# A change to a kernel

A Trainium2 kernel in raw Bass. Each change is traced through the code before it is run; then its result is given, and at the end why.

## The inputs

From the reference program:

~~~python
kernel_name = 'mk_adj_resnorm_d2_adj_64_5a3f1b'
~~~

The reference program's inputs, by name, type and shape:

~~~text
x: float32 [8, 3000, 64]
adj: float32 [8, 3000, 3000]
L0_gnn_kernel: float32 [4, 64, 16]
L0_gnn_attention_kernel: float32 [4, 64, 16]
L0_gnn_attention_kernel_2: float32 [4, 64, 16]
L0_gnn_bias: float32 [1, 1, 4, 16]
L1_gnn_Wm0: float32 [64, 64]
L1_gnn_Ws0: float32 [64, 64]
L1_gnn_b0: float32 [64]
L1_gnn_Wm1: float32 [64, 64]
L1_gnn_Ws1: float32 [64, 64]
L1_gnn_b1: float32 [64]
L1_gnn_Wm2: float32 [64, 64]
L1_gnn_Ws2: float32 [64, 64]
L1_gnn_b2: float32 [64]
~~~

## The kernel

This version passes the check below. Parts that the changes do not touch are left out, as marked.

~~~python
from contextlib import ExitStack
import concourse.bass as bass
from concourse import mybir
F32 = mybir.dt.float32
BF16 = mybir.dt.bfloat16
FP8 = mybir.dt.float8e4
U8 = mybir.dt.uint8
ALU = mybir.AluOpType
ACT = mybir.ActivationFunctionType
AX = mybir.AxisListType
B, N, F = 8, 3000, 64
H, D = 4, 16
HD = H * D
P = 125
T = N // P
CT = 4
C = CT * P
NC = N // C
PIECE = 2 * C
NJ = N // PIECE
BPP = PIECE // P
LAYERS = 3
PAIRS = H // 2
KS = 6 * D
KX = KS + 2
V = D + 1
# ... lines 27 to 47 stand in the diff
        def sb(name, shape, dt):
            return ctx.enter_context(nc.sbuf_tensor(name, shape, dt))
        def psum(name, shape, dt):
            return ctx.enter_context(nc.psum_tensor(name, shape, dt))
        def sem(name):
            return ctx.enter_context(nc.semaphore(name))
        AT = sb("AT", [P, T, N], U8)
        MT = sb("MT", [P, 2, T, C], BF16)
        FO = sb("FO", [KX, H, N], BF16)
        FS = sb("FS", [KS, 3, H, C], BF16)
        FQ = sb("FQ", [KX, 2, H, C], BF16)
        A32 = sb("A32", [P, 2, PIECE], F32)
        M16 = sb("M16", [P, 3, PIECE], BF16)
        E = sb("E", [128, 4, PIECE], F32)
        VA = sb("VA", [P, T, H, V], F32)
        OT = sb("OT", [128, C], F32)
        ON = sb("ON", [P, CT, H, V], F32)
        H0 = sb("H0", [P, T, HD], F32)
        ident = sb("ident", [128, 128], F32)
        ident16 = sb("ident16", [128, 128], BF16)
        cm = sb("cm", [P, H, NJ], F32)
        mx = sb("mx", [P, H], F32)
        sh = sb("sh", [P, H], F32)
        sh2 = sb("sh2", [P, H], F32)
        shift = sb("shift", [P, H, 2], BF16)
        den = sb("den", [P, CT, H], F32)
        rden = sb("rden", [P, CT, H], F32)
        wqk = sb("wqk", [F, 2 * HD], F32)
        wv = sb("wv", [F, HD], F32)
        biasb = sb("biasb", [P, HD], F32)
        HT = sb("HT", [F + 1, N], F32)
        W3 = sb("W3", [F + 1, LAYERS, 2 * F], F32)
        floor = sb("floor", [P, LAYERS], F32)
        mean = sb("mean", [P, T], F32)
        var = sb("var", [P, T], F32)
        std = sb("std", [P, T], F32)
        rstd = sb("rstd", [P, T], F32)
        work = MT[:, :, :, :].rearrange("p a t c -> p (a t c)").bitcast(F32)
        TF = T * F
        X = work[:, 0:TF].rearrange("p (t f) -> p t f", f=F)
        HC = work[:, TF:2 * TF].rearrange("p (t f) -> p t f", f=F)
        SELF = work[:, 2 * TF:3 * TF].rearrange("p (t f) -> p t f", f=F)
        TMP = work[:, 3 * TF:4 * TF].rearrange("p (t f) -> p t f", f=F)
        M3 = work[:, 4 * TF:4 * TF + T * 3 * F // 2].bitcast(BF16).rearrange("p (t c) -> p t c", c=3 * F)
        assert 4 * TF + T * 3 * F // 2 <= T * C
        free = E[:, :, :].rearrange("p s c -> p (s c)")
        xin = free[0:P, 0:2 * CT * F].rearrange("p (s t f) -> p s t f", s=2, f=F)
        at = 2 * CT * F
        xT = free[0:F, at:at + 2 * C].rearrange("p (s c) -> p s c", s=2)
        at += 2 * C
        rest = free[:, at:at + C]
        at += C
        parts = free[:, at:at + 3 * C].bitcast(BF16).rearrange("p (s a c) -> p s a c", s=2, a=3)
        assert at + 3 * C <= 4 * PIECE and 2 * HD == 128
        pA = psum("pA", [128, 2, 512], F32)
        pB = psum("pB", [128, 2, 2, 512], F32)
        pO = psum("pO", [128, 512], F32)
# ... lines 105 to 110 stand in the diff
        w_turned = sem("w_turned")
        w_placed = sem("w_placed")
        x_in = [sem("x_in0"), sem("x_in1")]
        x_turned = sem("x_turned")
        x_sb = sem("x_sb")
        proj_full = sem("proj_full")
        val_full = sem("val_full")
        high_done = sem("high_done")
        val_done = sem("val_done")
        rest_done = sem("rest_done")
        mid_done = sem("mid_done")
        parts_done = sem("parts_done")
        scr_out = [sem("scr_out0"), sem("scr_out1")]
        fo_in = sem("fo_in")
        fs_in = sem("fs_in")
        a_in = [sem("a_in0"), sem("a_in1")]
        m16_ready = sem("m16_ready")
        fq_ready = sem("fq_ready")
        sn_full = sem("sn_full")
# ... lines 130 to 137 stand in the diff
        sx_full = sem("sx_full")
        exp_done = sem("exp_done")
        pv_done = sem("pv_done")
        ot_done = sem("ot_done")
        fin = sem("fin")
        x_res = sem("x_res")
        ln = sem("ln")
        std_done = sem("std_done")
        x1_done = sem("x1_done")
# ... lines 147 to 155 left out
        add_done = sem("add_done")
        y_done = sem("y_done")
        y_out = sem("y_out")
        passed = sem("passed")
        x_v = x.rearrange("b (t p) f -> b p t f", p=P)
        out_v = out.rearrange("b (t p) f -> b p t f", p=P)
        adj_v = adj.rearrange("b (t p) (j c) -> b t j p c", p=P, c=PIECE)
        scr_v = scratch.rearrange("a p n -> p a n")
        id_p = ident[0:P, 0:P]
# ... lines 165 to 177 stand in the diff
        @block.sync
        def _(sp):
            for dst, src in ((wqk[:, 0:HD], att1), (wqk[:, HD:2 * HD], att2), (wv[:, :], kernel)):
                sp.dma_start(dst.rearrange("f (h d) -> f h d", h=H), src.rearrange("h f d -> f h d")
                             ).then_inc(w_loaded, 16)
            sp.dma_start(biasb[:, :], bias.rearrange("a b h d -> (a b h d)").partition_broadcast(P)
                         ).then_inc(w_loaded, 16)
            for l in range(LAYERS):
                sp.dma_start(SELF[0:F, l, :], ws[l]).then_inc(w_loaded, 16)
                sp.dma_start(TMP[0:F, l, :], wm[l]).then_inc(w_loaded, 16)
            sp.wait_ge(consts, N_CONST)
            for l in range(LAYERS):
# ... lines 190 to 196 stand in the diff
            def load_queries(k, slot):
                for g in range(6):
                    sp.dma_start(FS[D * g:D * g + D, slot, :, :],
                                 scratch[PART_S[g], 0:HD, bass.ds(k * C, C)].rearrange(
# ... lines 201 to 209 stand in the diff
                apart(sp)
# ... lines 211 to 217 stand in the diff
                    if c + 2 < NC:
                        load_x(b, c + 2)
                for s in scr_out:
                    sp.wait_ge(s, (b + 1) * (16 * NC // 2))
                apart(sp)
                for g in range(6):
                    sp.dma_start(FO[D * g:D * g + D, :, :],
                                 scratch[PART_O[g], HD:2 * HD, :].rearrange("(h d) n -> d h n", h=H)
                                 ).then_inc(fo_in, 16)
# ... lines 227 to 234 stand in the diff
                apart(sp)
                sp.wait_ge(at_done, (b + 1) * T)
                apart(sp)
                sp.dma_start(X, x_v[b]).then_inc(x_res, 16)
                sp.wait_ge(y_done, b + 2)
                apart(sp)
                sp.dma_start(out_v[b], HC).then_inc(y_out, 16)
                sp.wait_ge(y_out, (b + 1) * 16)
                apart(sp)
        @block.tensor
        def _(pe):
            mm = nc.tensor.matmul
            pe.wait_ge(ident_step, 3)
            pe.wait_ge(w_loaded, 16 * (4 + 3 * LAYERS))
            for l in range(LAYERS):
                for o, w in ((0, SELF), (F, TMP)):
                    last = nc.tensor.transpose(pA[0:F, 0, 2 * F * l + o:2 * F * l + o + F], w[0:F, l, :],
                                               ident[0:F, 0:F])
            last.then_inc(w_turned, 1)
            pe.wait_ge(w_placed, 1)
            def prologue(b):
                for c in range(NC + 1):
# ... lines 257 to 263 stand in the diff
                                                       id_p)
# ... lines 265 to 274 stand in the diff
                            last = mm(pB[0:P, 1, d % 2, F * t:F * t + F], xT[:, d % 2, P * t:P * t + P],
                                      wv[:, :], start=True, stop=True)
                        last.then_inc(val_full, 1)
# ... lines 278 to 353 stand in the diff
                for g in range(NC + 1):
                    if g < NC:
                        if g >= 2:
                            pe.wait_ge(ht_done, n * NC + g - 1)
                        apart(pe)
                        for t in range(CT):
                            last = nc.tensor.transpose(pA[0:F, g % 2, P * t:P * t + P], HC[:, CT * g + t, :],
                                                       id_p)
                        last.then_inc(ht_full, 1)
                    if g >= 1:
                        d = g - 1
                        pe.wait_ge(ht_done, n * NC + d + 1)
                        if d >= 2:
                            pe.wait_ge(m3_done, n * NC + d - 1)
                            pe.wait_ge(self_done, n * NC + d - 1)
                        for t in range(CT):
                            q = C * d + P * t
                            last = mm(wx[d % 2][0:P, 2 * F * t:2 * F * t + 2 * F], HT[:, q:q + P],
                                      W3[:, l, :], start=True, stop=True)
                        last.then_inc(wx_full, 1)
                pe.wait_ge(m3_done, (n + 1) * NC)
                apart(pe)
                for t in range(T):
                    if t % 2 == 0 and t >= 8:
                        pe.wait_ge(acc_done, n * (T // 2) + t // 2 - 3)
                        apart(pe)
                    for i in range(T):
                        last = mm(pAcc[0:P, t // 2 % 4, 3 * F * (t % 2):3 * F * (t % 2) + 3 * F],
                                  AT[:, i, P * t:P * t + P].bitcast(FP8), M3[:, i, :],
                                  start=(i == 0), stop=(i == T - 1))
                    if t % 2:
# ... lines 385 to 395 stand in the diff
        def _(dve):
            v = nc.vector
# ... lines 398 to 403 stand in the diff
            v.memset(floor[:, LAYERS - 1:LAYERS], NEG).then_inc(consts, 1)
# ... lines 405 to 416 stand in the diff
                    v.tensor_tensor(rest, pB[:, 0, c % 2, 0:C], parts[:, c % 2, 0, :], ALU.subtract
                                    ).then_inc(rest_done, 1)
                    dve.wait_ge(rest_done, n)
                    v.tensor_copy(parts[:, c % 2, 1, :], rest).then_inc(mid_done, 1)
                    dve.wait_ge(mid_done, n)
                    v.tensor_tensor(parts[:, c % 2, 2, :], rest, parts[:, c % 2, 1, :], ALU.subtract
                                    ).then_inc(parts_done, 1)
# ... lines 424 to 483 stand in the diff
                v.tensor_tensor(X, X, first_in, ALU.add).then_inc(ln, 1)
                dve.wait_ge(ln, n + 1)
                v.tensor_reduce(mean[:, :], X, AX.X, ALU.add).then_inc(ln, 1)
                dve.wait_ge(ln, n + 2)
                v.tensor_scalar(mean[:, :], mean[:, :], 1.0 / F, None, ALU.mult).then_inc(ln, 1)
                dve.wait_ge(ln, n + 3)
                v.tensor_tensor(X, X, bc(mean), ALU.subtract).then_inc(ln, 1)
                dve.wait_ge(ln, n + 4)
                v.tensor_tensor(TMP, X, X, ALU.mult).then_inc(ln, 1)
                dve.wait_ge(ln, n + 5)
                v.tensor_reduce(var[:, :], TMP, AX.X, ALU.add).then_inc(ln, 1)
                dve.wait_ge(ln, n + 6)
                v.tensor_scalar(var[:, :], var[:, :], 1.0 / F, EPS, ALU.mult, ALU.add).then_inc(ln, 1)
                dve.wait_ge(std_done, m)
                v.reciprocal(rstd[:, :], std[:, :]).then_inc(ln, 1)
                dve.wait_ge(ln, n + 8)
                v.tensor_tensor(dst, X, bc(rstd), ALU.mult).then_inc(done, 1)
            def layer(b, l):
                n = b * LAYERS + l
                for g in range(NC):
                    q = slice(CT * g, CT * g + CT)
                    wxm = wx[g % 2][0:P, :].rearrange("p (t c) -> p t c", t=CT)[:, :, F:2 * F]
                    dve.wait_ge(self_done, n * NC + g + 1)
                    if g >= 1:
                        dve.wait_ge(m3_done, n * NC + g)
                    v.tensor_tensor(TMP[:, q, :], wxm, M3[:, q, 0:F], ALU.subtract).then_inc(m3_step, 1)
                    dve.wait_ge(m3_step, (n * NC + g) * 2 + 1)
                    v.tensor_copy(M3[:, q, F:2 * F], TMP[:, q, :]).then_inc(m3_step, 1)
                    dve.wait_ge(m3_step, (n * NC + g) * 2 + 2)
                    v.tensor_tensor(M3[:, q, 2 * F:3 * F], TMP[:, q, :], M3[:, q, F:2 * F], ALU.subtract
                                    ).then_inc(m3_done, 1)
                for q in range(T // 2):
                    m = n * (T // 2) + q + 1
                    dve.wait_ge(acc_full, m)
                    v.tensor_reduce(TMP[:, 2 * q:2 * q + 2, :],
                                    pAcc[0:P, q % 4, 0:6 * F].rearrange("p (t a f) -> p t f a", t=2, a=3),
                                    AX.X, ALU.add).then_inc(acc_done, 1)
                    dve.wait_ge(acc_done, m)
                    v.tensor_tensor(HC[:, 2 * q:2 * q + 2, :], TMP[:, 2 * q:2 * q + 2, :],
# ... lines 523 to 535 stand in the diff
                with dve.Fori(0, LAYERS) as l:
                    layer(b, l)
                dve.wait_ge(x1_done, b + 1)
                dve.wait_ge(hc_ready, (b + 1) * (LAYERS + 1))
                layernorm(b * 16 + 8, b * 2 + 2, HC, HC, y_done)
        @block.scalar
        def _(act):
            cp = nc.scalar.copy
            act.wait_ge(consts, N_CONST)
            act.wait_ge(w_turned, 1)
            cp(W3[0:F, :, :], pA[0:F, 0, 0:2 * F * LAYERS].rearrange("p (l c) -> p l c", l=LAYERS)
               ).then_inc(w_placed, 1)
# ... lines 548 to 603 stand in the diff
                    if g < NC:
                        act.wait_ge(ht_full, n * NC + g + 1)
                        cp(HT[0:F, C * g:C * g + C], pA[0:F, g % 2, 0:C]).then_inc(ht_done, 1)
                    if g >= 1:
                        d = g - 1
                        q = slice(CT * d, CT * d + CT)
                        w = wx[d % 2][0:P, :].rearrange("p (t c) -> p t c", t=CT)
                        act.wait_ge(wx_full, n * NC + d + 1)
                        cp(M3[:, q, 0:F], w[:, :, F:2 * F])
# ... lines 613 to 622 stand in the diff
                with act.Fori(0, LAYERS) as l:
                    layer(b, l)
                root(b * 16 + 8, 1)
        @block.gpsimd
        def _(pool):
            g = nc.gpsimd
            g.memset(ident[:, :], 0.0).then_inc(ident_step, 1)
            pool.wait_ge(ident_step, 1)
            g.affine_select(out=ident[:, :], in_=ident[:, :], compare_op=ALU.not_equal, fill=1.0, base=0,
                            pattern=[[-1, 128]], channel_multiplier=1).then_inc(ident_step, 1)
# ... lines 633 to 666 stand in the diff
_INS = ["x", "adj", "L0_gnn_kernel", "L0_gnn_attention_kernel", "L0_gnn_attention_kernel_2", "L0_gnn_bias",
        "L1_gnn_Wm0", "L1_gnn_Ws0", "L1_gnn_b0", "L1_gnn_Wm1", "L1_gnn_Ws1", "L1_gnn_b1",
        "L1_gnn_Wm2", "L1_gnn_Ws2", "L1_gnn_b2"]
def kernel(**inputs):
    import concourse.bacc as bacc
    import numpy as np
    from concourse.bass_utils import run_bass_kernel_spmd
    nc = bacc.Bacc("TRN2", target_bir_lowering=False, num_devices=1, dynamic_dma_scratch_size=1024)
    arrays, args = {}, {}
    for name in _INS:
        a = np.ascontiguousarray(inputs[name])
        arrays[f"in_{name}"] = a
        args[name] = nc.dram_tensor(f"in_{name}", a.shape, mybir.dt.from_np(a.dtype), kind="ExternalInput").ap()
    out = nc.dram_tensor("out_0", (B, N, F), F32, kind="ExternalOutput").ap()
# ... lines 681 to 686 left out
~~~

## The check

Each version is built for the chip and then run in the instruction-level simulator with its race detector on. The run must end, and the outputs must be finite and agree with the reference within bounds. A version can fail by a data race, a semaphore race, a deadlock, NaN or inf, wrong values, a read of memory that it has not written, or a refusal by the build. The simulator fills memory that was never written with NaN and refuses most reads of bytes that still belong to an earlier tile.

## Change 1, to the kernel above

~~~diff
--- before.py
+++ after.py
@@ -27,21 +27,43 @@
 UNITS = CT * NJ * H
 assert UNITS == T * PAIRS
 PIECES = CT * NJ
-LAG = 3
+LAG = 5
 BIG = 2.0 ** 35
 ONE8 = 56.0
 EPS = 1e-5
 NEG = -3.0e38
 PART_S = (0, 0, 1, 1, 0, 2)
 PART_O = (0, 1, 0, 1, 2, 0)
-def region_plan():
-    plan = [(4 * p + 1, "mask", p) for p in range(PIECES)]
-    plan += [(12 * t + 14, "shift", t) for t in range(CT)]
+def turn_plan():
+    plan = [(4 * p + 1, "mask", p, 0) for p in range(PIECES)]
+    for t in range(CT):
+        step = (t + 1) * NJ * H + 4
+        plan.append((step % UNITS, "shift", t, step // UNITS))
+    plan.append((LAG + 5, "result", 0, 2))
     return sorted(plan)
-PLAN = region_plan()
-MISC_A, MISC_B = len(PLAN), 1
-MISC_GRAPH = NC * (MISC_A + MISC_B)
-TURN_OF = {(kind, i): n for n, (_, kind, i) in enumerate(PLAN)}
+PLAN = turn_plan()
+assert PLAN[-1][1:] == ("mask", PIECES - 1, 0)
+def back(k, n):
+    return k - n if isinstance(k, int) else (k[0], k[1] - n)
+def exists(k):
+    return not isinstance(k, int) or 0 <= k < NC
+def slot(k, n):
+    return k % n if isinstance(k, int) else (k[0] + k[1] % n) % n
+def upto(b, k, per, i):
+    if isinstance(k, int):
+        return b * (NC * per) + (k * per + i)
+    return (b * NC + k[0]) * per + (k[1] * per + i)
+def upto2(b, k, per, i):
+    if isinstance(k, int):
+        return (b * NC + k) * per + i
+    return (b * NC + k[0]) * per + (k[1] * per + i)
+def first_tile(k):
+    return k * CT if isinstance(k, int) else k[0] * CT + k[1] * CT
+def plan_of(k):
+    return [t for t in PLAN if exists(back(k, t[3]))]
+def unit_b(k, x):
+    c, u = (back(k, 1), x) if x >= 0 else (back(k, 2), x + UNITS)
+    return (c, u) if exists(c) else (None, -1)
 def build(nc, x, adj, kernel, att1, att2, bias, wm, ws, bb, out):
     scratch = nc.dram_tensor("scratch", (3, 2 * HD, N), BF16, kind="Internal").ap()
     with ExitStack() as ctx:
@@ -105,6 +127,7 @@
         misc = psum("misc", [128, 512], F32)
         misc16 = misc[:, :].bitcast(BF16).rearrange("p (b c) -> p b c", c=128)
         pAcc = pB[:, :, :, :].rearrange("p a b c -> p (a b) c")
+        wx = (pB[:, 0, 0, :], pB[:, 0, 1, :])
         w_loaded = sem("w_loaded")
         consts = sem("consts")
         ident_step = sem("ident_step")
@@ -130,8 +153,8 @@
         max_done = sem("max_done")
         stat = sem("stat")
         shift_done = sem("shift_done")
-        misc_full = sem("misc_full")
-        misc_done = sem("misc_done")
+        turned = {"mask": sem("mask_turned"), "shift": sem("shift_turned"), "result": sem("result_turned")}
+        placed = {"mask": sem("mask_placed"), "shift": sem("shift_placed"), "result": sem("result_placed")}
         at_done = sem("at_done")
         sm_full = sem("sm_full")
         relu_done = sem("relu_done")
@@ -165,13 +188,17 @@
         id16 = ident16[0:P, 0:P]
         def banks(ap):
             return ap.rearrange("p (a c) -> p a c", a=2)
-        def chunks(b, k):
-            return b * NC + k
-        def turns(b, k):
-            if isinstance(k, int) and k == 0:
-                return b * MISC_GRAPH
-            return b * MISC_GRAPH + k * (MISC_A + MISC_B) - MISC_B
-        N_CONST = 7
+        def bank_a(k, u):
+            alone = isinstance(k, int) and k == 0
+            return (pA[:, :, :], pB[:, 0, :, :], pB[:, 1, :, :])[u % 3 if alone else 0]
+        def last_chunk(k):
+            return isinstance(k, int) and k == NC - 1
+        def bank_b(k, u):
+            return (pB[:, 0, :, :], pB[:, 1, :, :], pA[:, :, :])[u % 3 if last_chunk(k) else u % 2]
+        PER_CHUNK = {"mask": PIECES, "shift": CT, "result": 1}
+        def nth(b, k, kind, i):
+            return upto(b, k, PER_CHUNK[kind], i + 1)
+        N_CONST = 8
         def apart(eng):
             eng.sem_inc(passed, 1)
         block = ctx.enter_context(nc.Block())
@@ -190,7 +217,7 @@
                 sp.dma_start(W3[F:F + 1, l, 0:F], bb[l].unsqueeze(0)).then_inc(w_loaded, 16)
             def load_x(b, c):
                 if c >= 2:
-                    sp.wait_ge(x_turned, chunks(b, c) - 1)
+                    sp.wait_ge(x_turned, upto(b, c, 1, -1))
                     apart(sp)
                 sp.dma_start(xin[:, c % 2, :, :], x_v[b, :, CT * c:CT * c + CT, :]
                              ).then_inc(x_in[c % 2], 16)
@@ -201,9 +228,9 @@
                                      "(h d) n -> d h n", h=H)).then_inc(fs_in, 16)
             def load_rows(b, k):
                 for p in range(PIECES):
-                    sp.wait_ge(m16_ready, chunks(b, k) * PIECES + p + 1)
+                    sp.wait_ge(m16_ready, upto(b, k, PIECES, p + 1))
                     apart(sp)
-                    sp.dma_start(A32[:, p % 2, :], adj_v[b, k * CT + p // NJ, p % NJ]
+                    sp.dma_start(A32[:, p % 2, :], adj_v[b, first_tile(k) + p // NJ, p % NJ]
                                  ).then_inc(a_in[p % 2], 16)
             with sp.Fori(0, B) as b:
                 sp.wait_ge(y_done, b + 1)
@@ -211,7 +238,7 @@
                 load_x(b, 0)
                 load_x(b, 1)
                 for c in range(NC):
-                    sp.wait_ge(parts_done, chunks(b, c) + 1)
+                    sp.wait_ge(parts_done, upto(b, c, 1, 1))
                     apart(sp)
                     sp.dma_start(scr_v[:, :, C * c:C * c + C], parts[:, c % 2, :, :]
                                  ).then_inc(scr_out[c % 2], 16)
@@ -227,8 +254,12 @@
                 load_queries(0, 0)
                 load_rows(b, 0)
                 load_queries(1, 1)
-                with sp.Fori(1, NC - 1) as k:
-                    load_rows(b, k)
+                load_rows(b, 1)
+                load_queries(2, 2)
+                with sp.Fori(2, NC - 1) as k:
+                    load_rows(b, (k, 0))
+                    sp.wait_ge(sm_full, upto(b, (k, -1), UNITS, 0))
+                    apart(sp)
                     load_queries(k + 1, (k + 1) % 3)
                 load_rows(b, NC - 1)
                 sp.wait_ge(relu_done, (b + 1) * (NC * UNITS))
@@ -257,7 +288,7 @@
                     if c < NC:
                         pe.wait_ge(x_in[c % 2], (b * (NC // 2) + c // 2 + 1) * 16)
                         if c >= 2:
-                            pe.wait_ge(x_sb, chunks(b, c) - 1)
+                            pe.wait_ge(x_sb, upto(b, c, 1, -1))
                         apart(pe)
                         for t in range(CT):
                             last = nc.tensor.transpose(pA[0:F, c % 2, P * t:P * t + P], xin[:, c % 2, t, :],
@@ -265,10 +296,10 @@
                         last.then_inc(x_turned, 1)
                     if c >= 1:
                         d = c - 1
-                        pe.wait_ge(x_sb, chunks(b, d) + 1)
+                        pe.wait_ge(x_sb, upto(b, d, 1, 1))
                         if d >= 2:
-                            pe.wait_ge(rest_done, chunks(b, d) - 1)
-                            pe.wait_ge(val_done, chunks(b, d) - 1)
+                            pe.wait_ge(rest_done, upto(b, d, 1, -1))
+                            pe.wait_ge(val_done, upto(b, d, 1, -1))
                         mm(pB[:, 0, d % 2, 0:C], wqk[:, :], xT[:, d % 2, :], start=True, stop=True
                            ).then_inc(proj_full, 1)
                         for t in range(CT):
@@ -278,76 +309,89 @@
             def scores_a(b, k, u):
                 t, j, h = u // (NJ * H), u // H % NJ, u % H
                 if u == 0:
-                    pe.wait_ge(fs_in, (chunks(b, k) + 1) * 96)
-                pe.wait_ge(max_done, chunks(b, k) * UNITS + u + 1)
+                    pe.wait_ge(fs_in, upto(b, k, 96, 96))
+                if not (isinstance(k, int) and k == 0):
+                    pe.wait_ge(max_done, upto(b, k, UNITS, u + 1))
+                elif u >= 3:
+                    pe.wait_ge(max_done, upto(b, k, UNITS, u - 1))
                 for a in range(2):
-                    last = mm(pA[0:P, a, 0:C], FS[:, k % 3, h, P * t:P * t + P],
+                    last = mm(bank_a(k, u)[0:P, a, 0:C], FS[:, slot(k, 3), h, P * t:P * t + P],
                               FO[0:KS, h, PIECE * j + C * a:PIECE * j + C * a + C], start=True, stop=True)
                 last.then_inc(sn_full, 1)
-            def turn(b, k, kind, i):
-                n = turns(b, k) + TURN_OF[kind, i]
-                pe.wait_ge(misc_done, n + 1)
+            def turn(b, k, n):
+                plan = plan_of(k)
+                _, kind, i, ago = plan[n]
+                if n > 0:
+                    _, before, j, c = plan[n - 1]
+                    pe.wait_ge(placed[before], nth(b, back(k, c), before, j))
+                elif not (isinstance(k, int) and k == 0):
+                    pe.wait_ge(placed["mask"], nth(b, back(k, 1), "mask", PIECES - 1))
                 if kind == "mask":
-                    pe.wait_ge(m16_ready, chunks(b, k) * PIECES + i + 3)
+                    pe.wait_ge(m16_ready, upto(b, k, PIECES, i + 3))
                     for s in range(BPP):
                         last = nc.tensor.transpose(misc16[0:P, s, 0:P], M16[:, i % 3, P * s:P * s + P], id16)
-                else:
-                    pe.wait_ge(shift_done, chunks(b, k) * CT + i + 1)
+                elif kind == "shift":
+                    pe.wait_ge(shift_done, nth(b, back(k, ago), "shift", i))
                     for h in range(H):
                         last = nc.tensor.transpose(misc16[KS:KX, h, 0:P], shift[:, h, :], id16)
-                last.then_inc(misc_full, 1)
+                else:
+                    pe.wait_ge(ot_done, nth(b, back(k, ago), "result", i))
+                    apart(pe)
+                    for t in range(CT):
+                        last = nc.tensor.transpose(misc[0:P, 128 * t:128 * t + 128], OT[:, P * t:P * t + P],
+                                                   ident[:, :])
+                last.then_inc(turned[kind], 1)
             def scores_b(b, k, u):
                 i, pair = u // PAIRS, u % PAIRS
-                pe.wait_ge(exp_done, chunks(b, k) * UNITS + u + 1)
+                if not last_chunk(k) or u < 2:
+                    pe.wait_ge(exp_done, upto2(b, k, UNITS, u + 1))
+                elif u == 2:
+                    pe.wait_ge(max_done, upto(b, NC, UNITS, 1))
+                else:
+                    pe.wait_ge(exp_done, upto2(b, k, UNITS, u))
                 for a in range(2):
                     h = 2 * pair + a
-                    last = mm(pB[0:P, u % 2, a, 0:C], FO[0:KS, h, P * i:P * i + P], FS[:, k % 3, h, :],
+                    last = mm(bank_b(k, u)[0:P, a, 0:C], FO[0:KS, h, P * i:P * i + P], FS[:, slot(k, 3), h, :],
                               start=True, stop=True)
                 last.then_inc(sm_full, 1)
             def exponent_b(b, k, u):
                 i, pair = u // PAIRS, u % PAIRS
                 if u == 0:
-                    pe.wait_ge(fq_ready, chunks(b, k) + 1)
-                    pe.wait_ge(misc_done, turns(b, k + 1) + 1)
-                pe.wait_ge(relu_done, chunks(b, k) * UNITS + u + 1)
+                    pe.wait_ge(fq_ready, upto(b, k, 1, 1))
+                    pe.wait_ge(placed["shift"], nth(b, k, "shift", CT - 1))
+                pe.wait_ge(relu_done, upto2(b, k, UNITS, u + 1))
                 for a in range(2):
                     h = 2 * pair + a
-                    last = mm(pB[0:P, u % 2, a, 0:C], FO[0:KX, h, P * i:P * i + P], FQ[:, k % 2, h, :],
+                    last = mm(bank_b(k, u)[0:P, a, 0:C], FO[0:KX, h, P * i:P * i + P], FQ[:, slot(k, 2), h, :],
                               start=False, stop=True, skip_group_check=True)
                 last.then_inc(sx_full, 1)
             def values_b(b, k, i):
-                pe.wait_ge(exp_done, chunks(b, k) * UNITS + 2 * i + 4)
+                pe.wait_ge(exp_done, upto2(b, k, UNITS, 2 * i + 4))
+                if i == 0 and not (isinstance(k, int) and k == 0):
+                    pe.wait_ge(ot_done, upto(b, k, 1, 0))
                 for h in range(H):
                     last = mm(pO[32 * h:32 * h + V, 0:C], VA[:, i, h, :],
                               E[0:P, (2 * i + h // 2) % 4, C * (h % 2):C * (h % 2) + C],
                               start=(i == 0), stop=(i == T - 1))
                 last.then_inc(pv_done, 1)
-            def region(b, k, a, bb_):
-                lag = LAG if a and bb_ else 0
-                plan = list(PLAN) if a else []
-                for s in range(UNITS + (4 if bb_ else 0)):
-                    if bb_ and s < UNITS:
-                        scores_b(b, k - 1, s)
-                    if a and 0 <= s - lag < UNITS:
-                        scores_a(b, k, s - lag)
-                    if bb_ and 1 <= s <= UNITS:
-                        exponent_b(b, k - 1, s - 1)
-                    if bb_ and s >= 4 and s % 2 == 0:
-                        values_b(b, k - 1, (s - 4) // 2)
-                    while plan and plan[0][0] == s - lag:
-                        turn(b, k, *plan.pop(0)[1:])
-                for _, kind, i in plan:
-                    turn(b, k, kind, i)
-                if bb_:
-                    pe.wait_ge(ot_done, (chunks(b, k - 1) + 1) * H)
-                    n = turns(b, k) + (MISC_A if a else 0)
-                    pe.wait_ge(misc_done, n + 1)
-                    apart(pe)
-                    for t in range(CT):
-                        last = nc.tensor.transpose(misc[0:P, 128 * t:128 * t + 128], OT[:, P * t:P * t + P],
-                                                   ident[:, :])
-                    last.then_inc(misc_full, 1)
-            wx = (pO, misc)
+            def body(b, k, steps=UNITS):
+                plan = plan_of(k)
+                n = 0
+                for r in range(steps):
+                    c, u = unit_b(k, r - LAG - 2)
+                    if c is not None:
+                        exponent_b(b, c, u)
+                    c, u = unit_b(k, r - LAG - 5)
+                    if c is not None and u % 2 == 0:
+                        values_b(b, c, u // 2)
+                    if exists(k) and r < UNITS:
+                        scores_a(b, k, r)
+                    while n < len(plan) and plan[n][0] == r:
+                        turn(b, k, n)
+                        n += 1
+                    c, u = unit_b(k, r - LAG)
+                    if c is not None:
+                        scores_b(b, c, u)
             def layer(b, l):
                 n = b * LAYERS + l
                 pe.wait_ge(hc_ready, b * (LAYERS + 1) + l + 1)
@@ -385,11 +429,15 @@
                         last.then_inc(acc_full, 1)
             with pe.Fori(0, B) as b:
                 prologue(b)
+                pe.wait_ge(rest_done, upto(b, NC, 1, 0))
+                pe.wait_ge(val_done, upto(b, NC, 1, 0))
                 pe.wait_ge(fo_in, (b + 1) * 96)
-                region(b, 0, True, False)
-                with pe.Fori(1, NC) as k:
-                    region(b, k, True, True)
-                region(b, NC, False, True)
+                body(b, 0)
+                body(b, 1)
+                with pe.Fori(2, NC) as k:
+                    body(b, (k, 0))
+                body(b, NC)
+                body(b, NC + 1, LAG + 6)
                 with pe.Fori(0, LAYERS) as l:
                     layer(b, l)
         @block.vector
@@ -398,6 +446,7 @@
             v.memset(FO[KS:KX, :, :], 1.0).then_inc(consts, 1)
             v.memset(VA[:, :, :, :], 1.0).then_inc(consts, 1)
             v.memset(OT[:, :], 0.0).then_inc(consts, 1)
+            v.memset(pO[:, :], 0.0).then_inc(consts, 1)
             v.memset(W3[:, :, :], 0.0).then_inc(consts, 1)
             v.memset(HT[F:F + 1, :], 1.0).then_inc(consts, 1)
             v.memset(floor[:, 0:LAYERS - 1], 0.0).then_inc(consts, 1)
@@ -405,12 +454,11 @@
             dve.sem_inc(max_done, 1)
             dve.sem_inc(y_done, 1)
             dve.sem_inc(exp_done, 2)
-            dve.sem_inc(misc_done, 1)
             dve.sem_inc(m16_ready, 2)
             dve.wait_ge(consts, N_CONST)
             def prologue(b):
                 for c in range(NC):
-                    n = chunks(b, c) + 1
+                    n = upto(b, c, 1, 1)
                     dve.wait_ge(high_done, n)
                     if c >= 1:
                         dve.wait_ge(parts_done, n - 1)
@@ -424,60 +472,73 @@
             def maximum_a(b, k, u):
                 p, h = u // H, u % H
                 if h == 0:
-                    dve.wait_ge(m16_ready, chunks(b, k) * PIECES + p + 3)
-                dve.wait_ge(sn_full, chunks(b, k) * UNITS + u + 1)
+                    dve.wait_ge(m16_ready, upto(b, k, PIECES, p + 3))
+                dve.wait_ge(sn_full, upto(b, k, UNITS, u + 1))
                 apart(dve)
-                v.tensor_tensor_reduce(pA[0:P, :, 0:C], pA[0:P, :, 0:C], banks(M16[:, p % 3, :]), 1.0, NEG,
+                pu = bank_a(k, u)[0:P, :, 0:C]
+                v.tensor_tensor_reduce(pu, pu, banks(M16[:, p % 3, :]), 1.0, NEG,
                                        ALU.add, ALU.max, cm[:, h, p % NJ:p % NJ + 1]).then_inc(max_done, 1)
-            def shifts_a(b, k, t):
-                n = (chunks(b, k) * CT + t) * 4
-                dve.wait_ge(max_done, chunks(b, k) * UNITS + (t + 1) * NJ * H + 1)
-                v.tensor_reduce(mx[:, :], cm[:, :, :], AX.X, ALU.max).then_inc(stat, 1)
-                dve.wait_ge(stat, n + 1)
-                v.tensor_scalar(sh2[:, :], mx[:, :], -1.25, None, ALU.mult).then_inc(stat, 1)
-                dve.wait_ge(stat, n + 2)
-                v.scalar_tensor_tensor(out=sh[:, :], in0=mx[:, :], scalar=-0.25, op0=ALU.mult,
-                                       in1=sh2[:, :], op1=ALU.min).then_inc(stat, 1)
-                dve.wait_ge(stat, n + 3)
-                v.tensor_copy(shift[:, :, 0], sh[:, :]).then_inc(stat, 1)
-                dve.wait_ge(stat, n + 4)
-                v.tensor_tensor(shift[:, :, 1], sh[:, :], shift[:, :, 0], ALU.subtract
-                                ).then_inc(shift_done, 1)
+            def shift_step(b, k, t, i):
+                n = nth(b, k, "shift", t) * 4 - 4
+                if i == 0:
+                    dve.wait_ge(max_done, upto(b, k, UNITS, (t + 1) * NJ * H + 1))
+                    v.tensor_reduce(mx[:, :], cm[:, :, :], AX.X, ALU.max).then_inc(stat, 1)
+                else:
+                    dve.wait_ge(stat, n + i)
+                if i == 1:
+                    v.tensor_scalar(sh2[:, :], mx[:, :], -1.25, None, ALU.mult).then_inc(stat, 1)
+                if i == 2:
+                    v.scalar_tensor_tensor(out=sh[:, :], in0=mx[:, :], scalar=-0.25, op0=ALU.mult,
+                                           in1=sh2[:, :], op1=ALU.min).then_inc(stat, 1)
+                if i == 3:
+                    v.tensor_copy(shift[:, :, 0], sh[:, :]).then_inc(stat, 1)
+                if i == 4:
+                    v.tensor_tensor(shift[:, :, 1], sh[:, :], shift[:, :, 0], ALU.subtract
+                                    ).then_inc(shift_done, 1)
             def relu_b(b, k, u):
                 if u == 0:
-                    dve.wait_ge(misc_done, turns(b, k + 1) + 1)
-                dve.wait_ge(sm_full, chunks(b, k) * UNITS + u + 1)
+                    dve.wait_ge(placed["mask"], nth(b, k, "mask", PIECES - 1))
+                dve.wait_ge(sm_full, upto(b, k, UNITS, u + 1))
                 i = u // PAIRS
-                v.scalar_tensor_tensor(out=pB[0:P, u % 2, :, 0:C], in0=pB[0:P, u % 2, :, 0:C], scalar=0.0,
-                                       op0=ALU.max, in1=MT[:, k % 2, i, :].unsqueeze(1).broadcast_to([P, 2, C]),
+                pu = bank_b(k, u)[0:P, :, 0:C]
+                v.scalar_tensor_tensor(out=pu, in0=pu, scalar=0.0, op0=ALU.max,
+                                       in1=MT[:, slot(k, 2), i, :].unsqueeze(1).broadcast_to([P, 2, C]),
                                        op1=ALU.add).then_inc(relu_done, 1)
-            def finish_b(b, k, n):
-                f = chunks(b, k) * 5
-                h0 = H0[:, bass.ds(k * CT, CT), :]
+            def finish_step(b, k, i):
+                h0 = H0[:, bass.ds(first_tile(k), CT), :]
                 h04 = h0.rearrange("p t (h d) -> p t h d", h=H)
-                dve.wait_ge(misc_done, n + 2)
-                v.tensor_scalar(den[:, :, :], ON[:, :, :, D], 1e-30, None, ALU.max).then_inc(fin, 1)
-                dve.wait_ge(fin, f + 1)
-                v.reciprocal(rden[:, :, :], den[:, :, :]).then_inc(fin, 1)
-                dve.wait_ge(fin, f + 2)
-                v.tensor_tensor(h04, ON[:, :, :, 0:D], rden[:, :, :].unsqueeze(3).broadcast_to([P, CT, H, D]),
-                                ALU.mult).then_inc(fin, 1)
-                dve.wait_ge(fin, f + 3)
-                v.tensor_tensor(h0, h0, biasb[:, :].unsqueeze(1).broadcast_to([P, CT, HD]), ALU.add
-                                ).then_inc(fin, 1)
-                dve.wait_ge(fin, f + 4)
-                v.tensor_scalar(h0, h0, 0.0, None, ALU.max).then_inc(fin, 1)
-            def region(b, k, a, bb_):
-                lag = LAG if a and bb_ else 0
-                for s in range(UNITS + lag):
-                    if a and 0 <= s - lag < UNITS:
-                        maximum_a(b, k, s - lag)
-                        if (s - lag + 1) % (NJ * H) == 0:
-                            shifts_a(b, k, (s - lag) // (NJ * H))
-                    if bb_ and s < UNITS:
-                        relu_b(b, k - 1, s)
-                if bb_:
-                    finish_b(b, k - 1, turns(b, k) + (MISC_A if a else 0))
+                if i == 0:
+                    dve.wait_ge(placed["result"], nth(b, k, "result", 0))
+                    v.tensor_scalar(den[:, :, :], ON[:, :, :, D], 1e-30, None, ALU.max).then_inc(fin, 1)
+                else:
+                    dve.wait_ge(fin, upto(b, k, 5, i))
+                if i == 1:
+                    v.reciprocal(rden[:, :, :], den[:, :, :]).then_inc(fin, 1)
+                if i == 2:
+                    v.tensor_tensor(h04, ON[:, :, :, 0:D],
+                                    rden[:, :, :].unsqueeze(3).broadcast_to([P, CT, H, D]),
+                                    ALU.mult).then_inc(fin, 1)
+                if i == 3:
+                    v.tensor_tensor(h0, h0, biasb[:, :].unsqueeze(1).broadcast_to([P, CT, HD]), ALU.add
+                                    ).then_inc(fin, 1)
+                if i == 4:
+                    v.tensor_scalar(h0, h0, 0.0, None, ALU.max).then_inc(fin, 1)
+            def body(b, k, steps=UNITS):
+                for r in range(steps):
+                    since, t = (r + 1) % (NJ * H), (r + 1) // (NJ * H) - 1
+                    c = k if t >= 0 else back(k, 1)
+                    small = [2 * since - 1, 2 * since] if since <= 2 and exists(c) else []
+                    if exists(k) and r < UNITS:
+                        maximum_a(b, k, r)
+                    if small and small[0] >= 1 and r < UNITS:
+                        shift_step(b, c, t % CT, small[0])
+                    c2, u = unit_b(k, r - LAG)
+                    if c2 is not None:
+                        relu_b(b, c2, u)
+                    if small and r < UNITS:
+                        shift_step(b, c, t % CT, small[1])
+                    if 0 <= r - LAG - 6 < 5 and exists(back(k, 2)):
+                        finish_step(b, back(k, 2), r - LAG - 6)
             def layernorm(n, m, first_in, dst, done):
                 def bc(s):
                     return s[:, :].unsqueeze(2).broadcast_to([P, T, F])
@@ -523,13 +584,14 @@
                                     SELF[:, 2 * q:2 * q + 2, :], ALU.add).then_inc(add_done, 1)
                 dve.wait_ge(add_done, (n + 1) * (T // 2))
                 v.tensor_scalar(HC, HC, floor[:, bass.ds(l, 1)], None, ALU.max).then_inc(hc_ready, 1)
-            wx = (pO, misc)
             with dve.Fori(0, B) as b:
                 prologue(b)
-                region(b, 0, True, False)
-                with dve.Fori(1, NC) as k:
-                    region(b, k, True, True)
-                region(b, NC, False, True)
+                body(b, 0)
+                body(b, 1)
+                with dve.Fori(2, NC) as k:
+                    body(b, (k, 0))
+                body(b, NC)
+                body(b, NC + 1, LAG + 11)
                 dve.wait_ge(x_res, (b + 1) * 16)
                 dve.wait_ge(fin, (b + 1) * (5 * NC))
                 layernorm(b * 16, b * 2 + 1, H0[:, :, :], HC, hc_ready)
@@ -548,56 +610,55 @@
             def prologue(b):
                 for c in range(NC + 1):
                     if c < NC:
-                        act.wait_ge(x_turned, chunks(b, c) + 1)
+                        act.wait_ge(x_turned, upto(b, c, 1, 1))
                         if c >= 2:
-                            act.wait_ge(val_full, chunks(b, c) - 1)
+                            act.wait_ge(val_full, upto(b, c, 1, -1))
                         cp(xT[:, c % 2, :], pA[0:F, c % 2, 0:C]).then_inc(x_sb, 1)
                     if c >= 1:
                         d = c - 1
-                        act.wait_ge(proj_full, chunks(b, d) + 1)
+                        act.wait_ge(proj_full, upto(b, d, 1, 1))
                         if d >= 2:
                             act.wait_ge(scr_out[d % 2], (b * (NC // 2) + d // 2) * 16)
                         cp(parts[:, d % 2, 0, :], pB[:, 0, d % 2, 0:C]).then_inc(high_done, 1)
-                        act.wait_ge(val_full, chunks(b, d) + 1)
+                        act.wait_ge(val_full, upto(b, d, 1, 1))
                         cp(VA[:, CT * d:CT * d + CT, :, 0:D],
                            pB[0:P, 1, d % 2, 0:CT * F].rearrange("p (t h d) -> p t h d", t=CT, h=H)
                            ).then_inc(val_done, 1)
-            def empty(b, k, kind, i):
-                act.wait_ge(misc_full, turns(b, k) + TURN_OF[kind, i] + 1)
+            def empty(b, k, n):
+                _, kind, i, ago = plan_of(k)[n]
+                c = back(k, ago)
+                act.wait_ge(turned[kind], nth(b, c, kind, i))
                 if kind == "mask":
                     t, j = i // NJ, i % NJ
-                    cp(MT[:, k % 2, BPP * j:BPP * j + BPP, P * t:P * t + P], misc16[0:P, :, 0:P]
-                       ).then_inc(misc_done, 1)
+                    cp(MT[:, slot(c, 2), BPP * j:BPP * j + BPP, P * t:P * t + P], misc16[0:P, :, 0:P]
+                       ).then_inc(placed[kind], 1)
+                elif kind == "shift":
+                    cp(FQ[KS:KX, slot(c, 2), :, P * i:P * i + P], misc16[KS:KX, 0:H, 0:P]).then_inc(placed[kind], 1)
                 else:
-                    cp(FQ[KS:KX, k % 2, :, P * i:P * i + P], misc16[KS:KX, 0:H, 0:P]).then_inc(misc_done, 1)
+                    cp(ON[:, :, :, :], misc[0:P, :].rearrange("p (t h v) -> p t h v", t=CT, h=H)[:, :, :, 0:V]
+                       ).then_inc(placed[kind], 1)
             def exp_b(b, k, u):
-                act.wait_ge(sx_full, chunks(b, k) * UNITS + u + 1)
-                if u >= 4:
-                    act.wait_ge(pv_done, chunks(b, k) * T + u // 2 - 1)
-                nc.scalar.activation(banks(E[0:P, u % 4, :]), pB[0:P, u % 2, :, 0:C], ACT.Exp, scale=0.2
+                act.wait_ge(sx_full, upto(b, k, UNITS, u + 1))
+                if u >= 4 or not (isinstance(k, int) and k == 0):
+                    act.wait_ge(pv_done, upto(b, k, T, u // 2 - 1))
+                nc.scalar.activation(banks(E[0:P, u % 4, :]), bank_b(k, u)[0:P, :, 0:C], ACT.Exp, scale=0.2
                                      ).then_inc(exp_done, 1)
-            def region(b, k, a, bb_):
-                lag = LAG if a and bb_ else 0
-                plan = list(PLAN) if a else []
-                for s in range(UNITS + (4 if bb_ else 0)):
-                    if bb_ and 1 <= s <= UNITS:
-                        exp_b(b, k - 1, s - 1)
-                    while plan and plan[0][0] == s - lag:
-                        empty(b, k, *plan.pop(0)[1:])
-                if bb_:
-                    act.wait_ge(pv_done, (chunks(b, k - 1) + 1) * T)
-                    for h in range(H):
-                        cp(OT[32 * h:32 * h + V, :], pO[32 * h:32 * h + V, 0:C]).then_inc(ot_done, 1)
-                for _, kind, i in plan:
-                    empty(b, k, kind, i)
-                if bb_:
-                    act.wait_ge(misc_full, turns(b, k) + (MISC_A if a else 0) + 1)
-                    cp(ON[:, :, :, :], misc[0:P, :].rearrange("p (t h v) -> p t h v", t=CT, h=H)[:, :, :, 0:V]
-                       ).then_inc(misc_done, 1)
+            def body(b, k, steps=UNITS):
+                plan = plan_of(k)
+                n = 0
+                for r in range(steps):
+                    c, u = unit_b(k, r - LAG - 1)
+                    if c is not None:
+                        exp_b(b, c, u)
+                    if r == LAG + 4 and exists(back(k, 2)):
+                        act.wait_ge(pv_done, upto(b, back(k, 1), T, 0))
+                        cp(OT[:, :], pO[:, 0:C]).then_inc(ot_done, 1)
+                    while n < len(plan) and plan[n][0] <= r:
+                        empty(b, k, n)
+                        n += 1
             def root(n, m):
                 act.wait_ge(ln, n + 7)
                 nc.scalar.activation(std[:, :], var[:, :], ACT.Sqrt).then_inc(std_done, 1)
-            wx = (pO, misc)
             def layer(b, l):
                 n = b * LAYERS + l
                 for g in range(NC + 1):
@@ -613,10 +674,12 @@
                         cp(SELF[:, q, :], w[:, :, 0:F]).then_inc(self_done, 1)
             with act.Fori(0, B) as b:
                 prologue(b)
-                region(b, 0, True, False)
-                with act.Fori(1, NC) as k:
-                    region(b, k, True, True)
-                region(b, NC, False, True)
+                body(b, 0)
+                body(b, 1)
+                with act.Fori(2, NC) as k:
+                    body(b, (k, 0))
+                body(b, NC)
+                body(b, NC + 1, LAG + 6)
                 root(b * 16, 0)
                 act.wait_ge(hc_ready, b * (LAYERS + 1) + 1)
                 cp(X, HC).then_inc(x1_done, 1)
@@ -633,34 +696,35 @@
             pool.wait_ge(ident_step, 2)
             g.tensor_copy(ident16[:, :], ident[:, :]).then_inc(ident_step, 1)
             def quarter(b, k):
-                pool.wait_ge(fs_in, (chunks(b, k) + 1) * 96)
+                pool.wait_ge(fs_in, upto(b, k, 96, 96))
                 if k >= 2:
-                    pool.wait_ge(sx_full, chunks(b, k - 1) * UNITS)
+                    pool.wait_ge(sx_full, upto(b, back(k, 1), UNITS, 0))
                 apart(pool)
-                g.tensor_scalar(FQ[0:KS, k % 2, :, :], FS[:, k % 3, :, :], 0.25, 1.0, ALU.mult, ALU.mult
+                g.tensor_scalar(FQ[0:KS, slot(k, 2), :, :], FS[:, slot(k, 3), :, :], 0.25, 1.0, ALU.mult, ALU.mult
                                 ).then_inc(fq_ready, 1)
             def mask(b, k, p):
-                pool.wait_ge(a_in[p % 2], (chunks(b, k) * (PIECES // 2) + p // 2 + 1) * 16)
+                pool.wait_ge(a_in[p % 2], upto(b, k, 8 * PIECES, (p // 2 + 1) * 16))
                 if p >= 3:
-                    pool.wait_ge(max_done, chunks(b, k) * UNITS + (p - 2) * H + 1)
-                    pool.wait_ge(misc_full, turns(b, k) + TURN_OF["mask", p - 3] + 1)
+                    pool.wait_ge(max_done, upto(b, k, UNITS, (p - 2) * H + 1))
+                    pool.wait_ge(turned["mask"], nth(b, k, "mask", p - 3))
                 elif k >= 1:
-                    pool.wait_ge(max_done, chunks(b, k - 1) * UNITS + (p - 2 + PIECES) * H + 1)
-                    pool.wait_ge(misc_full, turns(b, k - 1) + TURN_OF["mask", p - 3 + PIECES] + 1)
+                    pool.wait_ge(max_done, upto(b, back(k, 1), UNITS, (p - 2 + PIECES) * H + 1))
+                    pool.wait_ge(turned["mask"], nth(b, k, "mask", p - 3))
                 apart(pool)
                 g.tensor_scalar(M16[:, p % 3, :], A32[:, p % 2, :], -1.0, BIG, ALU.add, ALU.mult
                                 ).then_inc(m16_ready, 1)
             def adjacency8(b, k, t):
-                pool.wait_ge(misc_done, turns(b, k) + TURN_OF["mask", NJ * t + NJ - 1] + 2)
+                pool.wait_ge(placed["mask"], nth(b, k, "mask", NJ * t + NJ - 1))
                 q = C * k + P * t
                 apart(pool)
-                g.tensor_scalar(AT[:, :, q:q + P], MT[:, k % 2, :, P * t:P * t + P], ONE8 / BIG, ONE8,
+                g.tensor_scalar(AT[:, :, q:q + P], MT[:, slot(k, 2), :, P * t:P * t + P], ONE8 / BIG, ONE8,
                                 ALU.mult, ALU.add).then_inc(at_done, 1)
             with pool.Fori(0, B) as b:
                 for k in range(NC):
-                    quarter(b, k)
                     for p in range(PIECES):
                         mask(b, k, p)
+                        if p == 4:
+                            quarter(b, k)
                         if p % NJ == NJ - 1 and p >= 2 * NJ - 1:
                             adjacency8(b, k, p // NJ - 1)
                     adjacency8(b, k, CT - 1)
~~~

### Trace

1. Hunks in order.
- Constants: LAG 3→5. `turn_plan` replaces `region_plan`; `back`, `exists`, `slot`, `upto`, `plan_of`, `unit_b` are new.
- `wx` moves from pO/misc to pB banks 0 and 1.
- Semaphores `misc_full`/`misc_done` become `turned` and `placed`, one each for mask, shift and result.
- `bank_a`/`bank_b` rotate over three bank pairs for the first and last chunk; N_CONST 7→8.
- sync: the query loads for chunk k+1 wait on `sm_full`.
- tensor: `region` becomes `body`, called for k = 0, 1, a loop over 2..5, NC and NC+1; the result transpose becomes a plan entry; two prologue waits are added.
- vector: memset of pO; shift and finish work is cut into steps.
- scalar: `empty` by kind; one OT copy per chunk.
- gpsimd: `quarter` moves behind mask 4; waits are renamed.

2. Plan by hand. NC=6, UNITS=48, PIECES=12, NJ=3, H=4. Masks sit at 1,5,...,45. Shift steps are 16, 28, 40 and 52, so shift 3 is (4,"shift",3,1). Result is (10,"result",0,2). The last entry is mask 11 at 45, so the assert holds. `plan_of(0)` holds the masks and shifts 0..2; `plan_of(1)` adds shift 3; a tuple k gets everything; `plan_of(6)` is [shift 3, result]; `plan_of(7)` is [result], because back(7,1)=6 does not exist and back(7,2)=5 does.

3. Does the chunk-0 rotation overwrite live banks? u=0..2 take pA, pB0 and pB1 with no max_done wait. Before body 0, PE waits `rest_done` and `val_done` at 6(b+1), and x_sb was awaited in the prologue. From u=3 the wait is u-1, which with the initial 1 means u-2 maxima, hence unit u-3, the previous owner of the bank. Chunk 1 u=0 waits 49, all 48 maxima. Ordered.

4. Does the last-chunk rotation hold? exp_done starts at 2. u=0 waits 240+1, so chunk 4's unit 46 is finished (pB0); u=1 covers unit 47 (pB1). u=2 takes pA after `upto(b, NC, UNITS, 1)` = 289, all maxima plus the initial 1. u≥3 waits for u-2 exps, so unit u-3. Closed.

5. Does the B pipeline stall itself in a middle trip, body (3,0)? PE at r issues exponent r-7, values, scores_a, turns, scores_b r-5. scores_b(2) at r=7 needs exp(0); exponent(0) is issued earlier in that same r, and ACT runs exp(0) at its r=6 after values 22 (PE r=6). values_b(0) at r=10 waits `ot_done`; ACT copies OT at r=9 after exp(3), which needs exponent(3), issued by PE at r=10 ahead of the values. The OT copy needs 24 values per chunk, the last at r=8. No cycle here.

6. Could MT be overwritten while relu of chunk k-2 still runs? Body k mask 0 at r=1 writes blocks 0..7, while the units left are 43..47, blocks 21..23. Mask 2 (blocks 16..23) is emptied after exp(3) of chunk k-1, whose `sx_full` follows relu 47 of k-2. adjacency8 of k-2 precedes m16_ready of k on Pool. Ordered.

7. FS and fs_in: queries k+1 go to slot (k-2)%3 after `sm_full` reaches 48(k-1), all scores of k-2. Since load_rows(k) has waited m16_ready past mask (k,9), Pool has passed quarter(k) and its fs_in wait, so two chunks' increments do not mix. a_in counts 96 per chunk and slot, equal to 8*12. Fine.

8. wx in pB banks 0 and 1: pAcc uses them after `m3_done` reaches (n+1)*NC, which follows self_done; the next layer waits hc_ready, after every add. Fine.

9. Vector: shift step 0 reads cm at r=11, and `maximum_a` of r=12 writes cm[:,0,0] with no stat wait between. This is write-after-read on one in-order engine. The Trainium skill's Vector page says the next op does not start until the pipe empties, while warning only about read-after-write. A small remaining doubt about the detector, not a proven race. The stat chain (n+1..n+4) and shift reuse (step 3 comes after a scores unit issued behind the earlier turn) agree.

10. Turn waits, the misc bank guard. For n>0 the previous entry's `placed` is awaited with its own `back`. For n=0 and k not 0: `pe.wait_ge(placed["mask"], nth(b, back(k, 1), "mask", PIECES - 1))`.
- k=1: back is 0, value 72b+12, all chunk-0 masks. Good.
- k=(2,0): (6b+2)*12 + (-12+12) = 72b+24, two chunks. Good.
- k=6: back is 5, value 72b+60+12 = 72b+72. All masks of the graph exist. Good.
- k=7: does the branch run? `body(b, NC + 1, LAG + 6)` covers r=0..10; the plan is [result] at step 10, so `turn(b, 7, 0)` is called with n=0. back(7,1)=6. nth = upto(b,6,12,12) = 72b + 72 + 12 = 72b+84.

11. Who can raise placed["mask"] to 84 in graph 0? The only increment is in ACT's `empty` for kind mask, once per mask entry: 12 in each of bodies 0..5, total 72. plan_of(6) and plan_of(7) contain no masks. No initial increment exists; the dve `sem_inc(misc_done, 1)` is removed with no replacement. The next masks belong to graph 1, whose transposes PE itself would issue after this wait. PE stops at 72 < 84.

12. Followers: ACT at body 7 r=10 waits turned["result"] = 6, while PE has issued 5. DVE `finish_step` waits placed["result"] = 6. Then x_res may land, but fin never reaches 30, y_done stays at 1, and sync waits on it. Nothing else breaks the chain.

13. Remaining places: quarter behind mask 4 waits sx_full of chunk k-2, reached at body k r=6, while mask 5 is needed only at r=20, so no second cycle. The pO memset is fp32 and covers the gaps that the 128-partition OT copy reads; N_CONST=8 matches the added memset.

14. Weighing: the wait for 84 against 72 is met on every schedule at the end of the first graph. The cm reuse is only a doubt about the checker. The forecast is a hang of the tensor engine at the last result transpose.

Verdict before the run: it deadlocks (chance of passing: 3 in 100).

### Result

The version failed with a data race.

~~~text
RaceCondition: Single-core race (core 0)
WRITE(cm) without proper synchronization with prior op READ(cm) which is DVE instruction #51, but this WRITE is only synchronized with DVE instructions through #50.
Prior Instruction I-4782 : DVE TensorReduce wait:S[max_done]>=R[DVE_tmp_4779] out=[dt.float32@mx_set:[[4, 125], [1, 4]]] in=[dt.float32@cm_set:[[12, 125], [3, 4], [1, 3]]] op=AluOpType.max axis=AxisListType.X  update:S[stat]++1
Current Instruction I-4788 : DVE TENSOR_TENSOR_REDUCE_ADD_MAX out=[dt.float32@pA_set:[[1024, 125], [512, 2], [1, 500]], dt.float32@cm_set:[[12, 125], [1, 1]]] in=[dt.float32@pA_set:[[1024, 125], [512, 2], [1, 500]], dt.bfloat16@M16_set:[[3000, 125], [1, 1000]], -300000000000000000000000000000000000000, 1] isa_opcode=174 verify=True op_name=TENSOR_TENSOR_REDUCE_ADD_MAX rd1_en=True subdim=0 shape=CustomDveShape.TTSS imm2=0.0 row=1 perf_max=0 stateful=False 
~~~

## Trying a fix

Step 9 found it: the WRITE(cm), I-4788, is `maximum_a` at r=12; the READ(cm), I-4782, DVE instruction #51, is shift step 0 at r=11, whose `stat` increment nothing awaits first. Steps 10 and 11 found the hidden deadlock, 84 against 72; both are mended.

~~~diff
--- before.py
+++ after.py
@@ -326,5 +326,7 @@
                     pe.wait_ge(placed[before], nth(b, back(k, c), before, j))
                 elif not (isinstance(k, int) and k == 0):
-                    pe.wait_ge(placed["mask"], nth(b, back(k, 1), "mask", PIECES - 1))
+                    prev = back(k, 1)
+                    _, before, j, c = plan_of(prev)[-1]
+                    pe.wait_ge(placed[before], nth(b, back(prev, c), before, j))
                 if kind == "mask":
                     pe.wait_ge(m16_ready, upto(b, k, PIECES, i + 3))
@@ -530,4 +532,6 @@
                     small = [2 * since - 1, 2 * since] if since <= 2 and exists(c) else []
                     if exists(k) and r < UNITS:
+                        if small and small[0] == 1:
+                            dve.wait_ge(stat, nth(b, c, "shift", t % CT) * 4 - 3)
                         maximum_a(b, k, r)
                     if small and small[0] >= 1 and r < UNITS:
~~~

Before each first maximum of a row tile, the vector engine now awaits the reduce that read `cm`; at r=0 this names shift 3 of the chunk before. The increment is already issued, so no cycle arises. Body 7 awaits result 5 instead of mask 84, and bodies 1 to 6 keep their counts. The remaining risk is another race, in the new bank rotation or the semaphores, that the early stop hid. Chance of passing: 76 in 100.

The patched version passed the check.

The pass confirms both patches together; no run tested either hunk alone, and the hang was never run. The patched version was not run on a chip. The `stat` wait cures the fault for the check, and the other cures the hang. The forecast's "before each first maximum of a row tile" is false for body 0 at r=0, where `small` is empty; no wait is needed there.

## Why change 1 failed

The race detector's message sets the rule: a write after a read on VectorE needs a semaphore wait or an explicit drain between them. The passing kernel's `shifts_a` waited for `stat` n+1 to n+4 before any further maximum, which protected `cm`.

The hang has its own rule: a wait for at least a count needs increments that do not themselves depend on the waiting engine passing it. In the kernel before the change the single count `misc_done` covered every kind of turn.

The Trainium skill's PSUM page calls the VectorE queue strict FIFO, and its VectorE page warns of read-after-write. The later write follows a 1000-element stream, against a 12-element read, so the result on a chip is likely unharmed.

On a chip. Only the checker objects to this; by the code and the pages no harm to the result on a chip follows (not run).

The trace in hindsight. Step 9 found the pair, then set it aside as "a small remaining doubt about the detector". It took pipe draining on one engine for an order that the race detector accepts.

Step 14 then ranked the hang first as certain. The racing pair already occurs in body 0, long before body 7, so it is met first.

The hang in steps 10 to 12 recounts correctly, but the race stopped the check before it. The patched version picks the preceding body's real last entry with `plan_of(prev)[-1]`, which for k=7 is the result of chunk 4.

To carry over. When a chain of small steps is spread among other work on the same engine, check each operation moved in between against the buffers whose completion wait now comes later. Under this race detector, program order on VectorE does not order a write after a read.
